# A change to a kernel

A Trainium2 kernel in raw Bass. Each change is traced through the code before it is run; then its result is given, and at the end why.

## The inputs

From the reference program:

~~~python
kernel_name = 'mk_seq_preln_d1_jaxref_r4_e8a406'
~~~

The reference program's inputs, by name, type and shape:

~~~text
L0_attn_residual: float32 [2, 2048, 256]
L0_attn_W_key: float32 [16, 256, 64]
L0_attn_W_query: float32 [16, 256, 64]
L0_attn_W_values: float32 [16, 256, 64]
L0_attn_W_output: float32 [16, 64, 256]
L0_attn_Bias_key: float32 [16, 64]
L0_attn_Bias_query: float32 [16, 64]
L0_attn_Bias_values: float32 [16, 64]
L0_attn_Bias_output: float32 [256]
L0_ffn_qweights: int32 [6, 256, 256]
L0_ffn_scales: float32 [6, 256, 16]
L0_ffn_biases: float32 [6, 256]
L0_ffn_lora_a: float32 [6, 32, 256]
L0_ffn_lora_b: float32 [6, 256, 32]
L0_ffn_ln_gamma: float32 [3, 256]
L0_ffn_ln_beta: float32 [3, 256]
~~~

## The kernel

This version passes the check below. Parts that the changes do not touch are left out, as marked.

~~~python
from contextlib import ExitStack
import numpy as np
import concourse.bass as bass
from concourse import mybir
F32 = mybir.dt.float32
F32R = mybir.dt.float32r
BF16 = mybir.dt.bfloat16
I32 = mybir.dt.int32
ALU = mybir.AluOpType
ACT = mybir.ActivationFunctionType
AX = mybir.AxisListType
P = 128
CH = 512
# ... lines 14 to 18 left out
START = 1
# ... lines 20 to 25 left out
def layernorm_and_weights(nc, x, qweights, scales, lora_a, lora_b, xnt, wt):
# ... lines 27 to 31 left out
    with ExitStack() as ctx:
        def sb(name, shape, dt=F32):
            return ctx.enter_context(nc.sbuf_tensor(name, shape, dt))
        sems = []
        def sem(name):
            sems.append(ctx.enter_context(nc.semaphore(name)))
            return sems[-1]
# ... lines 39 to 79 left out
        with nc.Block() as block:
# ... lines 81 to 114 left out
            def _(dve):
                dve.wait_ge(w_loaded, START + 64 * n_layers)
                nc.vector.tensor_scalar(w_unit[:, :, :, :], q_in[:, :, :, :], 1.0 / 7.5, -1.0,
                                        ALU.mult, ALU.add).then_inc(w_units, 1)
                dve.wait_ge(w_units, START + 1)
                nc.vector.tensor_tensor(
                    w_deq[:, :, :, :].rearrange("p l h (g e) -> p (l h g) e", e=16),
                    w_unit[:, :, :, :].rearrange("p l h (g e) -> p (l h g) e", e=16),
                    sc_in[:, :, :, :].rearrange("p l h g -> p (l h g)").unsqueeze(2).to_broadcast(
                        [P, n_layers * halves * groups, 16]), ALU.mult).then_inc(w_dequant, 1)
                with dve.Fori(0, n_chunks // 2) as i:
                    for b in range(2):
# ... lines 127 to 134 left out
                        nc.vector.tensor_scalar(var_eps[:, b], mv[:, b, :, 1], LN_EPS, None,
                                                ALU.add).then_inc(var_done, 1)
                        dve.wait_ge(rstd_done, START + 2 * i + b + 1)
                        dve.wait_ge(x_turned, START + 2 * i)
                        for t in range(4):
                            last = nc.vector.tensor_scalar(xn[:, b, t, :], x_in[:, b, t, :], mv[:, b, t, 0:1],
                                                           rstd[:, b, t:t + 1], ALU.subtract, ALU.mult)
# ... lines 142 to 183 left out
                    if l >= 2:
                        act.wait_ge(w_summed, START + l - 1)
                    nc.scalar.copy(lbt[:, l % 2], ps_b[0:R, 0:D]).then_inc(lbt_ready, 1)
                take_lora_b(0)
                for l in range(n_layers):
                    if l + 1 < n_layers:
                        take_lora_b(l + 1)
                    act.wait_ge(w_summed, START + l + 1)
                    nc.scalar.copy(w_t[:, l], ps_w[:, l % 2]).then_inc(wt_ready, 1)
                with act.Fori(0, n_chunks // 2) as i:
                    for b in range(2):
                        act.wait_ge(x_turned, START + 2 * i + b + 1)
                        act.wait_ge(xt_stored[b], START + 16 * i)
                        nc.scalar.copy(xt[:, b], ps_x[:, b]).then_inc(xt_ready, 1)
def tiles_of(group):
    order = [2, 3, 1, 0] if group == 3 else list(range(group + 1))
    out = []
    for chunk in order:
        for half in range(2):
            tile, at = [], 0
            for r in (2 * half, 2 * half + 1):
                q0 = 128 * r if chunk == group else 0
                w = CH - q0
                if at and at + w > CH:
                    at = CH
                tile.append((4 * chunk + r, q0, w, at))
                at += w
            out.append(tile)
    return out
GROUPS = [3, 2, 1, 0]
TILES = [(g, tile) for g in GROUPS for tile in tiles_of(g)]
NT = len(TILES)
FIRST_TILE = {g: min(t for t in range(NT) if TILES[t][0] == g) for g in GROUPS}
FIRST_USE = {c: min(t for t in range(NT) if TILES[t][1][0][0] // 4 == c) for c in GROUPS}
LAST_TILE = {g: max(t for t in range(NT) if TILES[t][0] == g) for g in GROUPS}
GAP = 2
SLOTS = 6 * NT
NP_SLOTS = 3
def pool_ops_before(t):
    n = 0
    for k in range(min(t, LAST_TILE[1] + 1)):
        n += 2 if k == FIRST_TILE[TILES[k][0]] else 4
    return n
POOL_OPS = pool_ops_before(NT)
def probs_slot(i, t):
    return (NT * i + t) % NP_SLOTS
MAX_UNITS = [(qb, u, min(CH, 128 * (qb + 1) - CH * u))
             for c in GROUPS for u in range(c, -1, -1) for qb in range(4 * c + 3, 4 * c - 1, -1)]
NMAX = len(MAX_UNITS)
NPROJ = 12
PROJ_CHUNKS = [3, 2, 1, 0]
PROJ_SLOT = [3 * u for u in range(NPROJ)]
MAX_AT = [11, 13, 15, 17, 19, 21, 25, 27, 29, 31, 33, 35, 38, 41, 44, 47, 50, 53, 56, 59, 61, 65, 68, 71, 75, 77, 80, 85,
          87, 89, 92, 95, 97, 99, 101, 104, 109, 111, 113, 115]
LAST_MAX = {c: max(v for v in range(NMAX) if MAX_UNITS[v][0] // 4 == c) for c in GROUPS}
HEAD = [slice(64 * h, 64 * h + 64) for h in range(2)]
# ... lines 240 to 246 stand in the diff
def values_pair(i, kind, c):
    return i if (kind, c) == ("vt", 0) else i + 1
def pair_of(i, kind, c):
    return i if kind == "den" else values_pair(i, kind, c)
BANKS = 3
def background(n_pairs_in_all):
    order = [("proj", 0, u) for u in range(NPROJ)] + [("max", 0, n) for n in range(NMAX)]
    order += [(kind, 0, c) for kind, c in FIN_FIRST]
    for i in range(n_pairs_in_all):
        for n in range(SLOTS + 1):
            if i + 1 < n_pairs_in_all:
                order += [("proj", i + 1, u) for u in range(NPROJ) if PROJ_SLOT[u] == n]
                order += [("max", i + 1, v) for v in range(NMAX) if MAX_AT[v] == n]
            order += [(kind, pair_of(i, kind, c), c) for kind, c, at in FIN
                      if at == n and pair_of(i, kind, c) < n_pairs_in_all]
    first, users, counts = {}, [], {"proj": 0, "max": 0, "fin": 0}
    for use in order:
        kind = use[0] if use[0] in counts else "fin"
        first[use] = len(users)
        for _ in range(2 if kind == "max" else 1):
            counts[kind] += 1
            users.append((kind, counts[kind]))
    return first, users
FIN_FIRST = [("mt", 3), ("mt", 2), ("mt", 1), ("mt", 0), ("vt", 3), ("vt", 2), ("vt", 1)]
NFIRST = len(FIN_FIRST)
def attention(nc, xnt, w_qkv, b_qkv, parts, max_kept, kept, inverses, ot):
    n_chunks, _, halves, _ = xnt.shape
    n_b = n_chunks // 4
    n_pairs = w_qkv[0].shape[0] // 2
    N = n_b * n_pairs
    S = 4 * CH
    with ExitStack() as ctx:
        def sb(name, shape, dt=F32):
            return ctx.enter_context(nc.sbuf_tensor(name, shape, dt))
        sems = []
        def sem(name):
            sems.append(ctx.enter_context(nc.semaphore(name)))
            return sems[-1]
        ident = sb("ident", [P, P])
        ident_bf = sb("ident_bf", [P, P], BF16)
        never_above = sb("never_above", [P, P], BF16)
        mask_q = sb("mask_q", [P, CH])
        ones64 = sb("ones64", [P, 64])
        ones_row = sb("ones_row", [P, CH], BF16)
        keys_after = sb("keys_after", [32, 4, 2, 16])
        masked_bias = sb("masked_bias", [P, 1])
        w_in = sb("w_in", [P, halves, 3, P])
        bias = sb("bias", [P, 3])
        xs = sb("xs", [P, 4, halves, CH])
        split = [sb(f"split{b}", [P, 4, CH], F32R) for b in range(2)]
        vt = sb("vt", [P, S])
        q_bf = sb("q_bf", [P, S], BF16)
        k_bf = sb("k_bf", [P, S], BF16)
        partial = sb("partial", [P, 2, 16, 5])
        neg_max = sb("neg_max", [P, 4, 8])
        rows = sb("rows", [40, 4, P], F32R)
        m_row, e8 = rows[0:8], rows[32:40].bitcast(F32)
        junk = sb("junk", [P, BANKS, CH], BF16)
        wait_here = sb("wait_here", [P, 4])
        qq = sb("qq", [P, 2, S], F32R)
        qm = sb("qm", [P, 2, S], F32R)
# ... lines 308 to 315 stand in the diff
        masked_den = sb("masked_den", [32, 2, 4, 2, 16])
        e0 = sb("e0", [P, 2, CH])
        masked_num = sb("masked_num", [P, CH])
        num = sb("num", [P, 2, CH])
        den_rows = sb("den_rows", [P, CH])
        den_sq = sb("den_sq", [32, 2, 16])
        total = sb("total", [32, 2, 16])
        inverse = sb("inverse", [32, 2, 16])
        scale = sb("scale", [P, 2, CH])
        o_out = sb("o_out", [P, 2, CH])
        ps_s = ctx.enter_context(nc.psum_tensor("ps_s", [P, 2, 2 * CH], F32))
        ps_bg = ctx.enter_context(nc.psum_tensor("ps_bg", [P, BANKS, CH], F32))
        ps_o = ctx.enter_context(nc.psum_tensor("ps_o", [P, CH], F32))
        place, users = background(N)
        zeroed = sem("zeroed")
        shaped = sem("shaped")
        set_up = sem("set_up")
        consts = sem("consts")
        counted = sem("counted")
        w_loaded = sem("w_loaded")
        xs_loaded = [sem(f"xs_loaded{c}") for c in range(4)]
        proj_done = sem("proj_done")
        hi_ready = sem("hi_ready")
        proj_read = sem("proj_read")
        bf_ready = sem("bf_ready")
        max_scores = sem("max_scores")
        max_read = sem("max_read")
        max_ready = sem("max_ready")
        split_kept = [sem(f"split_kept{b}") for b in range(2)]
        stack_in = [sem(f"stack_in{c}") for c in range(4)]
        row_in = [sem(f"row_in{c}") for c in range(4)]
        fin_written = sem("fin_written")
        fin_read = sem("fin_read")
        s_ready = sem("s_ready")
        p_ready = sem("p_ready")
        pv_done = sem("pv_done")
        added = sem("added")
        added_last = sem("added_last")
        sums_ready = sem("sums_ready")
        tail_ready = sem("tail_ready")
        after_ready = sem("after_ready")
        above_ready = sem("above_ready")
        row_kept = sem("row_kept")
        e_ready = sem("e_ready")
        e_kept = sem("e_kept")
        e_sq_in = sem("e_sq_in")
        e0_in = [sem(f"e0_in{b}") for b in range(2)]
        masked_den_ready = sem("masked_den_ready")
        masked_num_ready = sem("masked_num_ready")
        den_sq_in = sem("den_sq_in")
        total_ready = sem("total_ready")
        inverse_ready = sem("inverse_ready")
        inverse_kept = sem("inverse_kept")
        scale_in = [sem(f"scale_in{b}") for b in range(2)]
        num_ready = sem("num_ready")
        o_ready = sem("o_ready")
        o_stored = [sem(f"o_stored{b}") for b in range(2)]
        def cols(c):
            return slice(CH * c, CH * (c + 1))
        def fin_before(i, k):
            return NFIN * i + NFIRST + sum(pair_of(i, kind, c) < N for kind, c, at in FIN[:k])
        def fin_index(kind, c):
            return [e[:2] for e in FIN].index((kind, c))
        def bank(kind, j, n, h=0):
            return ps_bg[:, (place[kind, j, n] + h) % BANKS, :]
        def nth(i, group):
            return 4 * i + 3 - group
        start_counts(nc, sems)
        with nc.Block() as block:
            @block.sync
            def _(sp):
                def load_weights(j):
                    sp.wait_ge(proj_read, START + NPROJ * j)
                    pair = j % n_pairs
                    for m in range(3):
                        for s in range(halves):
                            sp.dma_start(w_in[:, s, m, :].rearrange("p (n h) -> p n h", n=2),
                                         w_qkv[m].rearrange("(a n) (s p) h -> a s p n h", n=2, p=P)[pair, s]
                                         ).then_inc(w_loaded, 16)
                        sp.dma_start(bias[:, m:m + 1],
                                     b_qkv[m].rearrange("(a n) (h o) -> a (n h) o", n=2, o=1)[pair]
                                     ).then_inc(w_loaded, 16)
                def load_x(batch, c):
                    sp.wait_ge(proj_done, START + NPROJ * n_pairs * batch)
                    sp.dma_start(xs[:, c], xnt[4 * batch + c]).then_inc(xs_loaded[c], 16)
                def keep_split(j, c):
                    k = PROJ_CHUNKS.index(c)
                    sp.wait_ge(proj_read, START + NPROJ * j + 3 * k + 2)
                    for h in range(2):
                        sp.dma_start(parts[j % 2, c].rearrange("z p h t -> h p z t")[h],
                                     split[k % 2][64 * h:64 * h + 64, :, :].bitcast(F32)).then_inc(split_kept[k % 2], 16)
                def install(j, c):
                    k = PROJ_CHUNKS.index(c)
                    sp.wait_ge(split_kept[k % 2], START + 64 * j + 32 * (k // 2 + 1))
                    of = parts[j % 2, c]
                    for dst, src in ((qq[:, :, cols(c)], of[0:2].rearrange("z p h t -> (z p) h t")),
                                     (kk[0:64, :, cols(c)], of[2]), (kk[64:128, :, cols(c)], of[2]),
                                     (qm[0:64, :, cols(c)], of[0]), (kl[0:64, :, cols(c)], of[3])):
                        sp.dma_start(dst.bitcast(F32), src).then_inc(stack_in[c], 16)
                def keep_max(j, c, written):
                    sp.wait_ge(fin_read, START + written)
                    sp.dma_start(max_kept[j % 2, c], m_row[:, c, :].bitcast(F32)).then_inc(row_kept, 16)
                def install_max(j, c):
                    sp.wait_ge(row_kept, START + 16 * (nth(j, c) + 1))
                    sp.dma_start(qm[64:65, :, cols(c)].bitcast(F32),
# ... lines 421 to 424 left out
                def keep_masked(j, c):
                    sp.wait_ge(e_ready, START + nth(j, c) + 1)
# ... lines 427 to 433 left out
                def spread_masked(i, c):
                    if nth(i, c) >= 2:
                        sp.wait_ge(masked_num_ready, START + nth(i, c) - 1)
                    for h in range(2):
                        sp.dma_start(e0[64 * h:64 * h + 64, c % 2, :],
                                     kept[i % 2, c, 4 * h:4 * h + 4].rearrange("r (o t) -> o (r t)", o=1).to_broadcast(
                                         [64, CH])).then_inc(e0_in[c % 2], 16)
                def take_den(i, c):
                    sp.wait_ge(fin_read, START + fin_before(i, fin_index("den", c)) + 1)
                    sp.wait_ge(inverse_ready, START + nth(i, c))
# ... lines 444 to 446 left out
                def put_inverse(i, c):
                    sp.wait_ge(inverse_ready, START + nth(i, c) + 1)
                    sp.dma_start(inverses[c % 2].rearrange("h (p e) -> p h e", e=16), inverse[:, :, :]
                                 ).then_inc(inverse_kept, 16)
                def spread_inverse(i, c):
                    sp.wait_ge(inverse_kept, START + 16 * (nth(i, c) + 1))
                    if nth(i, c) >= 2:
                        sp.wait_ge(o_ready, START + nth(i, c) - 1)
# ... lines 455 to 457 left out
                def store_heads(i, c):
                    sp.wait_ge(o_ready, START + nth(i, c) + 1)
# ... lines 460 to 467 left out
                for c in GROUPS:
# ... lines 469 to 474 left out
                for i in range(N):
                    more = i + 1 < N
# ... lines 477 to 498 left out
                    if i + 2 < N:
# ... lines 500 to 513 left out
                    if more:
                        install_max(i + 1, 3)
                    spread_masked(i, 0)
                    if more:
                        install_chunk(i + 1, 2)
                        keep_max(i + 1, 2, fin_before(i, fin_index("mt", 2)) + 1)
                        keep_masked(i + 1, 2)
                    take_den(i, 2)
                    if more:
                        install_max(i + 1, 2)
                    put_inverse(i, 2)
                    spread_inverse(i, 2)
                    if more:
                        install_chunk(i + 1, 1)
                    take_den(i, 1)
                    store_heads(i, 2)
                    if more:
                        keep_max(i + 1, 1, fin_before(i, fin_index("mt", 1)) + 1)
                        keep_masked(i + 1, 1)
                    put_inverse(i, 1)
                    if more:
                        install_max(i + 1, 1)
                        keep_max(i + 1, 0, fin_before(i, fin_index("mt", 0)) + 1)
                        keep_masked(i + 1, 0)
                spread_inverse(N - 1, 1)
                take_den(N - 1, 0)
                store_heads(N - 1, 1)
                put_inverse(N - 1, 0)
                spread_inverse(N - 1, 0)
                store_heads(N - 1, 0)
                for b in range(2):
                    sp.wait_ge(o_stored[b], START + 16 * 2 * N)
            @block.gpsimd
            def _(pool):
                g = nc.gpsimd
                for tile in (ident, ident_bf, never_above, mask_q):
                    g.memset(tile[:, :], 0.0).then_inc(zeroed, 1)
                pool.wait_ge(zeroed, START + 4)
                for tile in (ident, ident_bf):
                    g.affine_select(out=tile[:, :], in_=tile[:, :], compare_op=ALU.not_equal, fill=1.0,
                                    base=0, pattern=[[-1, P]], channel_multiplier=1).then_inc(shaped, 1)
                g.affine_select(out=never_above[:, :], in_=never_above[:, :], compare_op=ALU.is_ge, fill=NEVER,
                                base=0, pattern=[[1, P]], channel_multiplier=-1).then_inc(shaped, 1)
                tri = mask_q[:, CH - P:CH]
                g.affine_select(out=tri, in_=tri, compare_op=ALU.is_ge, fill=NEVER,
                                base=0, pattern=[[-1, P]], channel_multiplier=1).then_inc(shaped, 1)
                pool.wait_ge(counted, START + 1)
                for h in range(2):
                    col = partial[:, h, 15, 4:5]
                    g.affine_select(out=col, in_=col, compare_op=ALU.not_equal, fill=NEVER,
                                    base=-(P - 1), pattern=[[0, 1]], channel_multiplier=1).then_inc(shaped, 1)
                g.iota(keys_after[:, :, :, :], pattern=[[-CH, 4], [0, 2], [-1, 16]], base=S - 1,
                       channel_multiplier=-16, allow_small_or_imprecise_dtypes=True).then_inc(after_ready, 1)
                def masked_denominators(i):
                    pool.wait_ge(after_ready, START + 1)
                    pool.wait_ge(e_sq_in, START + 16 * (i + 1))
                    if i >= 2:
# ... lines 571 to 580 stand in the diff
                        if t == FIRST_TILE[group]:
                            if group == 1:
                                pool.wait_ge(fin_written, START + fin_before(i, fin_index("den", 3)) + 1)
                            else:
                                pool.wait_ge(fin_written, START + fin_before(i, 0))
                            for h in range(2):
                                pr = probs[h][:, probs_slot(i, t)]
                                g.tensor_tensor(acc[h][:, group % 2, :], pr[:, 0:CH], pr[:, CH:2 * CH], ALU.add).then_inc(added, 1)
                            n += 2
                            continue
                        for kb, q0, w, at in tile:
                            for h in range(2):
                                pool.wait_ge(added, START + POOL_OPS * i + n - 1)
# ... lines 594 to 600 stand in the diff
                    k = place[kind, j, n] + h
                    if k >= BANKS:
                        reader, count = users[k - BANKS]
                        pe.wait_ge({"proj": proj_read, "max": max_read, "fin": fin_read}[reader], START + count)
                def project(j, u):
                    c, m = PROJ_CHUNKS[u // 3], u % 3
                    if u == 0:
                        pe.wait_ge(w_loaded, START + 144 * (j + 1))
                    if m == 0:
                        pe.wait_ge(xs_loaded[c], START + 16 * (j // n_pairs + 1))
                    bank_read("proj", j, u)
                    for s in range(halves):
                        mm = pe.matmul(bank("proj", j, u), w_in[:, s, m, :], xs[:, c, s, :],
                                       start=(s == 0), stop=(s == halves - 1))
                    mm.then_inc(proj_done, 1)
                def max_unit(j, n):
                    qb, u, w = MAX_UNITS[n]
                    pe.wait_ge(bf_ready, START + 4 * j + PROJ_CHUNKS.index(u) + 1)
                    for h in range(2):
                        bank_read("max", j, n, h)
                        pe.matmul(bank("max", j, n, h)[:, 0:w], q_bf[HEAD[h], qb * P:(qb + 1) * P],
                                  k_bf[HEAD[h], CH * u:CH * u + w], start=True, stop=True).then_inc(max_scores, 1)
                def turn_max(j, c):
                    pe.wait_ge(max_ready, START + 4 * j + (3 - c) + 1)
                    bank_read("mt", j, c)
                    pe.matmul(bank("mt", j, c)[0:8, 0:P], neg_max[:, c, :], ident[:, :],
                              start=True, stop=True).then_inc(fin_written, 1)
                def turn_values(j, c):
                    bank_read("vt", j, c)
                    for r in range(4):
                        mm = pe.transpose(bank("vt", j, c)[:, r * P:(r + 1) * P], vt[:, CH * c + r * P:CH * c + (r + 1) * P],
                                          ident[:, :])
                    mm.then_inc(fin_written, 1)
                def denominators(i, group):
                    bank_read("den", i, group)
                    to = bank("den", i, group)
                    if group:
                        if i < N - 1:
                            pe.wait_ge(added, START + POOL_OPS * i + pool_ops_before(LAST_TILE[group] + 1))
                        else:
                            pe.wait_ge(added_last, START + pool_ops_before(LAST_TILE[group] + 1))
                        for h in range(2):
                            mm = pe.matmul(to[64 * h:64 * h + 64, :], ones64[:, :], acc[h][:, group % 2, :],
                                           start=True, stop=True, skip_group_check=True)
                    else:
                        for t in range(FIRST_TILE[0], NT):
                            for kb, q0, w, at in TILES[t][1]:
                                for h in range(2):
                                    mm = pe.matmul(to[64 * h:64 * h + 64, q0:q0 + w], ones64[:, :],
                                                   probs[h][:, probs_slot(i, t), at:at + w],
                                                   start=(kb == 0), stop=(kb == 3), skip_group_check=True)
                    mm.then_inc(fin_written, 1)
                def scores_wait(i, t, h):
                    group, tile = TILES[t]
                    if h == 0 and t == FIRST_TILE[group]:
                        pe.wait_ge(row_in[group], START + 16 * (i + 1))
                    if h == 0 and t == 0:
# ... lines 658 to 677 left out
                def weighted(i, t, n):
                    group, tile = TILES[t]
                    kb, q0, w, at = tile[n]
                    if n == 0:
                        pe.wait_ge(p_ready, START + 2 * NT * i + 2 * t + 2)
                        if t == FIRST_TILE[group]:
                            pe.wait_ge(num_ready, START + 4 * i + (3 - group))
                    first = t == FIRST_TILE[group] and n == 0
                    last = t == LAST_TILE[group] and n == 1
                    for h in range(2):
                        mm = pe.matmul(ps_o[64 * h:64 * h + 64, q0:q0 + w], v[:, kb, 64 * h:64 * h + 64],
# ... lines 689 to 692 left out
                def between(i, n):
                    for u in range(NPROJ):
                        if PROJ_SLOT[u] == n and i + 1 < N:
                            project(i + 1, u)
                    for u in range(NMAX):
                        if MAX_AT[u] == n and i + 1 < N:
                            max_unit(i + 1, u)
                    for k, (kind, c, at) in enumerate(FIN):
                        if at != n or pair_of(i, kind, c) >= N:
                            continue
                        if kind == "vt":
# ... lines 704 to 722 left out
                for i in range(N):
                    for t in range(NT):
                        ni, nt = (i, t + 1) if t < NT - 1 else (i + 1, 0)
                        for h in range(2):
                            if ni < N:
                                scores_wait(ni, nt, h)
                                pe.wait_ge(p_ready, START + 2 * NT * i + 2 * t + h + 1)
                            for n in range(2):
                                if ni < N:
# ... lines 732 to 738 left out
            def _(act):
# ... lines 740 to 749 left out
                def evacuate(j, kind, c, written):
                    act.wait_ge(fin_written, START + written)
                    if kind == "vt":
                        nc.scalar.copy(v[:, 4 * c:4 * c + 4, :].rearrange("p b h -> p (b h)"), bank("vt", j, c)
# ... lines 754 to 758 left out
                    else:
                        act.wait_ge(den_sq_in, START + 32 * nth(j, c))
                        nc.scalar.copy(den_rows[:, :], bank("den", j, c)).then_inc(fin_read, 1)
                def masked_weight(j, c, written):
# ... lines 763 to 766 left out
                    act.wait_ge(above_ready, START + nth(j, c) + 1)
# ... lines 768 to 775 left out
                for i in range(N):
                    for t in range(NT):
                        group, tile = TILES[t]
                        width = tile[1][3] + tile[1][2]
                        for h in range(2):
                            act.wait_ge(s_ready, START + 2 * NT * i + 2 * t + h + 1)
                            if h == 0:
                                user = NT * i + t - NP_SLOTS
                                if user >= 0:
                                    act.wait_ge(pv_done, START + user + 1)
                                    if user < NT * (N - 1):
                                        act.wait_ge(added, START + POOL_OPS * (user // NT) + pool_ops_before(user % NT + 1))
                                    else:
                                        act.wait_ge(added_last, START + pool_ops_before(user % NT + 1))
                                    if user % NT >= FIRST_TILE[0]:
                                        act.wait_ge(fin_written, START + fin_before(i, 0))
                            nc.scalar.activation(probs[h][:, probs_slot(i, t), 0:width], ps_s[:, h, 0:width], ACT.Exp,
                                                 scale=SCORE_SCALE).then_inc(p_ready, 1)
                        if i and t == 0:
                            evacuate(i - 1, "den", 0, fin_before(i, 0))
                        for n in range(6 * t, 6 * t + 6):
                            for u in range(NPROJ):
                                if PROJ_SLOT[u] == n and i + 1 < N:
                                    high(i + 1, u)
                            for k, (kind, c, at) in enumerate(FIN):
                                if at == n and pair_of(i, kind, c) < N:
                                    evacuate(pair_of(i, kind, c), kind, c, fin_before(i, k) + 1)
                evacuate(N - 1, "den", 0, fin_before(N - 1, NFIN))
            @block.vector
            def _(dve):
                e = nc.vector
                def low(j, u):
                    c, m = PROJ_CHUNKS[u // 3], u % 3
                    if m == 2:
                        dve.wait_ge(proj_done, START + NPROJ * j + u + 1)
                        e.tensor_scalar(vt[:, cols(c)], bank("proj", j, u), bias[:, 2:3], None,
                                        ALU.add).then_inc(proj_read, 1)
                        return
                    dve.wait_ge(hi_ready, START + 8 * j + 2 * (u // 3) + m + 1)
                    part = split[u // 3 % 2]
                    e.scalar_tensor_tensor(part[:, 2 * m + 1, :], bank("proj", j, u), bias[:, m:m + 1],
                                           part[:, 2 * m, :].bitcast(F32), ALU.add, ALU.subtract
                                           ).then_inc(proj_read, 1)
                    if m == 0:
                        e.tensor_copy(q_bf[:, cols(c)], part[:, 0, :].bitcast(F32))
                    else:
                        e.tensor_copy(k_bf[:, cols(c)], part[:, 2, :].bitcast(F32)).then_inc(bf_ready, 1)
                def take_max(j, n):
                    qb, u, w = MAX_UNITS[n]
                    c = qb // 4
                    for h in range(2):
                        of = bank("max", j, n, h)[:, 0:w]
                        k = (place["max", j, n] + h) % BANKS
                        to = partial[:, h, qb, u:u + 1]
                        dve.wait_ge(max_scores, START + 2 * (NMAX * j + n) + h + 1)
                        if u == c:
                            e.memset(wait_here[:, k:k + 1], 0.0)
                            e.tensor_tensor_reduce(junk[:, k, 0:w], of, mask_q[:, CH - w:CH], 1.0,
                                                   3 * NEVER, ALU.add, ALU.max, to).then_inc(max_read, 1)
                        else:
                            e.reduce_max(to, of, AX.X).then_inc(max_read, 1)
                    if n == LAST_MAX[c]:
                        dve.wait_ge(max_read, START + 2 * (NMAX * j + n + 1))
                        e.tensor_reduce(neg_max[:, c, :].rearrange("p (h r) -> p h r", h=2),
# ... lines 840 to 866 stand in the diff
                    dve.wait_ge(masked_den_ready, START + i + 1)
                    dve.wait_ge(inverse_ready, START + n)
                    e.tensor_tensor(total[:, :, :], den_sq[:, :, :], masked_den[:, i % 2, group], ALU.add
                                    ).then_inc(total_ready, 1)
                    dve.wait_ge(total_ready, START + n + 1)
                    dve.wait_ge(inverse_kept, START + 16 * n)
                    e.reciprocal(inverse[:, :, :], total[:, :, :]).then_inc(inverse_ready, 1)
                def normalise(i, group):
                    n = nth(i, group)
                    dve.wait_ge(scale_in[group % 2], START + 32 * (2 * i + (3 - group) // 2 + 1))
                    dve.wait_ge(num_ready, START + n + 1)
                    dve.wait_ge(o_stored[group % 2], START + 16 * (2 * i + (3 - group) // 2))
                    e.tensor_tensor(o_out[:, group % 2, :], num[:, group % 2, :], scale[:, group % 2, :], ALU.mult
                                    ).then_inc(o_ready, 1)
                def add_last(t):
                    group, tile = TILES[t]
                    n = pool_ops_before(t)
                    dve.wait_ge(p_ready, START + 2 * NT * (N - 1) + 2 * t + 2)
                    if t == FIRST_TILE[group]:
                        if group == 1:
                            dve.wait_ge(fin_written, START + fin_before(N - 1, fin_index("den", 3)) + 1)
                        else:
                            dve.wait_ge(fin_written, START + fin_before(N - 1, 0))
                        for h in range(2):
                            pr = probs[h][:, probs_slot(N - 1, t)]
                            e.tensor_tensor(acc[h][:, group % 2, :], pr[:, 0:CH], pr[:, CH:2 * CH], ALU.add
                                            ).then_inc(added_last, 1)
                        return
                    for kb, q0, w, at in tile:
                        for h in range(2):
                            dve.wait_ge(added_last, START + n - 1)
                            e.tensor_tensor(acc[h][:, group % 2, q0:q0 + w], acc[h][:, group % 2, q0:q0 + w],
                                            probs[h][:, probs_slot(N - 1, t), at:at + w], ALU.add
                                            ).then_inc(added_last, 1)
                            n += 1
                e.memset(partial[:, :, :, 0:4], 3 * NEVER)
                e.memset(partial[:, :, :, 4:5], MASKED_RAW)
                e.memset(ones_row[:, :], 1.0).then_inc(counted, 1)
# ... lines 905 to 911 stand in the diff
                dve.wait_ge(shaped, START + 6)
                e.memset(kl[64:65, :, :].bitcast(F32), 1.0).then_inc(consts, 1)
                dve.wait_ge(consts, START + 1)
                dve.wait_ge(w_loaded, START + 144)
                for u in range(NPROJ):
                    low(0, u)
                for n in range(NMAX):
                    take_max(0, n)
                for c in (3, 2, 1):
                    scan(0, c)
                for i in range(N):
                    for n in range(SLOTS + 1):
                        for g in (1, 0):
                            if i and n == INVERT_SLOT[g] - SLOTS:
                                invert(i - 1, g)
# ... lines 927 to 934 stand in the diff
                            if PROJ_SLOT[u] == n and i + 1 < N:
                                low(i + 1, u)
                        for u in range(NMAX):
                            if MAX_AT[u] == n and i + 1 < N:
                                take_max(i + 1, u)
                        for k, (kind, c, at) in enumerate(FIN):
                            if at == n and kind == "vt" and values_pair(i, kind, c) < N:
                                scan(values_pair(i, kind, c), c)
                        if i == N - 1 and n % 6 == 1 and n // 6 <= LAST_TILE[1]:
                            add_last(n // 6)
                        for g in GROUPS:
                            if n == INVERT_SLOT[g]:
                                invert(i, g)
                            if n == NORMAL_SLOT[g]:
                                normalise(i, g)
                normalise(N - 1, 1)
                invert(N - 1, 0)
                normalise(N - 1, 0)
LANES = 4
def feed_forward(nc, x, ot, wt, w_out, b_out, biases, gamma, beta, out):
    n_chunks = x.shape[0]
    D = w_out.shape[1]
    halves = D // P
    n_pairs = w_out.shape[0] // P
    n_blk = gamma.shape[0]
    n_rounds = n_chunks // 2
    with ExitStack() as ctx:
        def sb(name, shape, dt=F32):
            return ctx.enter_context(nc.sbuf_tensor(name, shape, dt))
        sems = []
        def sem(name):
            sems.append(ctx.enter_context(nc.semaphore(name)))
            return sems[-1]
        ident = sb("c_ident", [P, P])
        minus_half = sb("c_minus_half", [P, 4])
        wo = sb("c_wo", [P, n_pairs, D])
        w = sb("c_w", [P, 2 * n_blk, halves, D])
        b_out_row = sb("c_b_out_row", [P, D])
        b1_row = sb("c_b1_row", [P, n_blk, D])
        b2 = sb("c_b2", [P, n_blk, halves])
        ga = sb("c_ga", [P, n_blk, halves])
        be = sb("c_be", [P, n_blk, halves])
        o_in = [sb(f"c_o_in{b}", [P, n_pairs, CH]) for b in range(2)]
        x_in = [sb(f"c_x_in{b}", [P, 4, D]) for b in range(2)]
        x1 = [sb(f"c_x1{L}", [P, 4, D]) for L in range(LANES)]
        y = [sb(f"c_y{L}", [P, 4, D]) for L in range(LANES)]
        z = [sb(f"c_z{L}", [P, 4, D]) for L in range(LANES)]
        ht = [sb(f"c_ht{L}", [P, halves, CH]) for L in range(LANES)]
        yt = [sb(f"c_yt{L}", [P, halves, CH]) for L in range(LANES)]
        stats = [sb(f"c_stats{L}", [P, 4, 6]) for L in range(LANES)]
        mv = [sb(f"c_mv{L}", [P, 4, 2]) for L in range(LANES)]
        var_eps = [sb(f"c_var{L}", [P, 4]) for L in range(LANES)]
        rstd = [sb(f"c_rstd{L}", [P, 4]) for L in range(LANES)]
        ps = [ctx.enter_context(nc.psum_tensor(f"c_ps{L}", [P, 2, CH], F32)) for L in range(LANES)]
        ps_y = [ps[L][:, :, :].rearrange("p b (t d) -> p (b t) d", d=D) for L in range(LANES)]
        wait_here = sb("c_wait_here", [P, 1])
        zeroed = sem("c_zeroed")
# ... lines 992 to 1022 left out
        with nc.Block() as block:
# ... lines 1024 to 1054 left out
            def _(pool):
# ... lines 1056 to 1061 left out
                def add_bias(g):
                    b = g % 2
                    pool.wait_ge(x_loaded[b], START + 16 * (g // 2 + 1))
                    nc.gpsimd.tensor_tensor(x_in[b][:, :, :], x_in[b][:, :, :],
                                            b_out_row[:, :].unsqueeze(1).to_broadcast([P, 4, D]),
                                            ALU.add).then_inc(xb_ready[b], 1)
# ... lines 1068 to 1202 left out
            def _(dve):
                e = nc.vector
                def normalised(g, k, src):
# ... lines 1206 to 1215 left out
                    e.tensor_scalar(var_eps[L][:, :], mv[L][:, :, 1], LN_EPS, None, ALU.add).then_inc(var_done[L], 1)
                def scaled(g, k, src):
# ... lines 1218 to 1221 left out
                    for t in range(4):
                        a = e.tensor_scalar(z[L][:, t, :], src[:, t, :], mv[L][:, t, 0:1], rstd[L][:, t:t + 1],
                                            ALU.subtract, ALU.mult)
                    a.then_inc(z_ready[L], 1)
                def take_heads(g):
# ... lines 1227 to 1229 left out
                    e.tensor_tensor(x1[L][:, :, :], ps_y[L], x_in[b][:, :, :], ALU.add).then_inc(y_taken[L], 1)
                    normalised(g, 0, x1[L])
                def take_first(g, k):
# ... lines 1233 to 1236 left out
                    e.tensor_tensor(y[L][:, :, :], ps_y[L], b1_row[:, k, :].unsqueeze(1).to_broadcast([P, 4, D]),
                                    ALU.add).then_inc(y_taken[L], 1)
                    normalised(g, k + 1, y[L])
                def take_second(g, k):
                    L = g % LANES
                    dve.wait_ge(h_summed[L], START + n_blk * (g // LANES) + k + 1)
                    for s in range(halves):
                        a = e.scalar_tensor_tensor(ht[L][:, s, :], ps[L][:, s, :], b2[:, k, s:s + 1],
                                                   ht[L][:, s, :], ALU.add, ALU.add)
                    a.then_inc(h_ready[L], 1)
                def finish(g):
# ... lines 1248 to 1250 left out
                    e.tensor_tensor(y[L][:, :, :], ps_y[L], x1[L][:, :, :], ALU.add).then_inc(y_taken[L], 1)
# ... lines 1252 to 1275 left out
def program(nc, residual, w_key, w_query, w_values, w_output, b_key, b_query, b_values, b_output,
            qweights, scales, biases, lora_a, lora_b, ln_gamma, ln_beta, out):
    B, S, D = residual.shape
    n_heads, _, H = w_key.shape
    n_chunks = B * S // CH
# ... lines 1281 to 1285 left out
    x = residual.rearrange("b (c t p) d -> (b c) p t d", c=S // CH, p=P)
    y = out.rearrange("b (c t p) d -> (b c) p t d", c=S // CH, p=P)
# ... lines 1288 to 1313 left out
~~~

## The check

Each version is built for the chip and then run in the instruction-level simulator with its race detector on. The run must end, and the outputs must be finite and agree with the reference within bounds. A version can fail by a data race, a semaphore race, a deadlock, NaN or inf, wrong values, a read of memory that it has not written, or a refusal by the build. The simulator fills memory that was never written with NaN and refuses most reads of bytes that still belong to an earlier tile.

## Change 1, to the kernel above

~~~diff
--- before.py
+++ after.py
@@ -240,7 +240,7 @@
 FIN = [("vt", 0, 3), ("vt", 3, 50), ("den", 3, 60), ("mt", 3, 72), ("vt", 2, 86), ("mt", 2, 96), ("den", 2, 98),
        ("den", 1, 110), ("vt", 1, 113), ("mt", 1, 114), ("mt", 0, 119), ("den", 0, SLOTS)]
 NFIN = len(FIN)
-MASKED_SLOT = {3: 30, 2: 68, 1: 101, 0: 118}
+MASKED_TILE = {3: 5, 2: 11, 1: 16, 0: 18}
 MASKED_DEN_TILE = 6
 INVERT_SLOT = {3: 68, 2: 106, 1: 118, 0: SLOTS + 8}
 NORMAL_SLOT = {3: 77, 2: 115, 1: SLOTS + 7, 0: SLOTS + 17}
@@ -308,8 +308,7 @@
         kk = sb("kk", [P, 2, S], F32R)
         kl = sb("kl", [P, 2, S], F32R)
         v = sb("v", [P, 16, P])
-        v_sum = sb("v_sum", [P, S])
-        v_tail = sb("v_tail", [P, 5])
+        v_from = sb("v_from", [P, 4, CH + 1])
         probs = [sb(f"probs{h}", [P, NP_SLOTS, 2 * CH]) for h in range(2)]
         acc = [sb(f"acc{h}", [P, 2, CH]) for h in range(2)]
         e_sq = sb("e_sq", [32, 4, 2, 16])
@@ -571,10 +570,20 @@
                         pool.wait_ge(total_ready, START + 4 * (i - 1))
                     g.tensor_tensor(masked_den[:, i % 2], e_sq[:, :, :, :], keys_after[:, :, :, :],
                                     ALU.mult).then_inc(masked_den_ready, 1)
+                def masked_part(i, group):
+                    n = nth(i, group)
+                    pool.wait_ge(e0_in[group % 2], START + 32 * (2 * i + (3 - group) // 2 + 1))
+                    pool.wait_ge(sums_ready, START + 4 * i + (3 - group) + 1)
+                    pool.wait_ge(num_ready, START + n)
+                    g.tensor_tensor(masked_num[:, :], v_from[:, group, 1:CH + 1],
+                                    e0[:, group % 2, :], ALU.mult).then_inc(masked_num_ready, 1)
                 for i in range(N - 1):
                     n = 0
                     for t in range(LAST_TILE[1] + 1):
                         group, tile = TILES[t]
+                        for c in (3, 2, 1):
+                            if t == MASKED_TILE[c]:
+                                masked_part(i, c)
                         if t == MASKED_DEN_TILE:
                             masked_denominators(i)
                         pool.wait_ge(p_ready, START + 2 * NT * i + 2 * t + 2)
@@ -594,7 +603,10 @@
                                 g.tensor_tensor(acc[h][:, group % 2, q0:q0 + w], acc[h][:, group % 2, q0:q0 + w],
                                                 probs[h][:, probs_slot(i, t), at:at + w], ALU.add).then_inc(added, 1)
                                 n += 1
+                    masked_part(i, 0)
                 masked_denominators(N - 1)
+                for c in GROUPS:
+                    masked_part(N - 1, c)
             @block.tensor
             def _(pe):
                 def bank_read(kind, j, n, h=0):
@@ -840,27 +852,20 @@
                                         partial[:, :, 4 * c:4 * c + 4, :], AX.X, ALU.max,
                                         negate=True).then_inc(max_ready, 1)
                 def scan(j, c):
-                    e.tensor_tensor_scan(out=v_sum[:, cols(c)], data0=ones_row[:, :], data1=vt[:, cols(c)],
-                                         initial=0.0, op0=ALU.mult, op1=ALU.add).then_inc(sums_ready, 1)
-                    dve.wait_ge(sums_ready, START + 4 * j + (3 - c) + 1)
                     if c < 3:
-                        dve.wait_ge(tail_ready, START + 4 * j + (3 - c))
-                    e.tensor_tensor(v_tail[:, c:c + 1], v_tail[:, c + 1:c + 2], v_sum[:, CH * c + CH - 1:CH * c + CH],
-                                    ALU.add).then_inc(tail_ready, 1)
-                def masked_part(i, group):
-                    n = nth(i, group)
-                    dve.wait_ge(e0_in[group % 2], START + 32 * (2 * i + (3 - group) // 2 + 1))
-                    dve.wait_ge(tail_ready, START + 4 * (i + 1))
-                    dve.wait_ge(num_ready, START + n)
-                    e.scalar_tensor_tensor(masked_num[:, :], v_sum[:, cols(group)], v_tail[:, group:group + 1],
-                                           e0[:, group % 2, :], ALU.subtract, ALU.mult).then_inc(masked_num_ready, 1)
+                        dve.wait_ge(sums_ready, START + 4 * j + (3 - c))
+                        e.tensor_copy(v_from[:, c, CH:CH + 1], v_from[:, c + 1, 0:1]).then_inc(tail_ready, 1)
+                        dve.wait_ge(tail_ready, START + 3 * j + (3 - c))
+                    e.tensor_tensor_scan(out=v_from[:, c, 0:CH][:, ::-1], data0=ones_row[:, :],
+                                         data1=vt[:, cols(c)][:, ::-1], initial=v_from[:, c, CH:CH + 1],
+                                         op0=ALU.mult, op1=ALU.add).then_inc(sums_ready, 1)
                 def take_numerator(i, group):
                     n = nth(i, group)
                     dve.wait_ge(pv_done, START + NT * i + LAST_TILE[group] + 1)
                     dve.wait_ge(masked_num_ready, START + n + 1)
                     if n >= 2:
                         dve.wait_ge(o_ready, START + n - 1)
-                    e.tensor_tensor(num[:, group % 2, :], ps_o[:, :], masked_num[:, :], ALU.subtract).then_inc(num_ready, 1)
+                    e.tensor_tensor(num[:, group % 2, :], ps_o[:, :], masked_num[:, :], ALU.add).then_inc(num_ready, 1)
                 def invert(i, group):
                     n = nth(i, group)
                     dve.wait_ge(den_sq_in, START + 32 * (n + 1))
@@ -905,7 +910,7 @@
                 e.memset(qm[64:128, :, :].bitcast(F32), 0.0)
                 e.memset(kl[64:128, :, :].bitcast(F32), 0.0)
                 e.memset(ones64[:, :], 1.0)
-                e.memset(v_tail[:, :], 0.0)
+                e.memset(v_from[:, 3, CH:CH + 1], 0.0)
                 e.memset(masked_bias[:, :], MASKED)
                 e.memset(neg_max[:, :, :], 0.0).then_inc(set_up, 1)
                 dve.wait_ge(set_up, START + 1)
@@ -927,8 +932,6 @@
                             if i and n == NORMAL_SLOT[g] - SLOTS:
                                 normalise(i - 1, g)
                         for g in GROUPS:
-                            if n == MASKED_SLOT[g]:
-                                masked_part(i, g)
                             if n == 6 * (LAST_TILE[g] + 1):
                                 take_numerator(i, g)
                         for u in range(NPROJ):
~~~

### Trace

1. Hunks in order.
   - `MASKED_SLOT` becomes `MASKED_TILE`, so the schedule of the masked part is in tiles.
   - `v_sum` [P,2048] and `v_tail` [P,5] become `v_from` [P,4,513], fp32.
   - On the pool: a new `masked_part`, called at tiles 5, 11 and 16, after each pair's loop, and four times for pair N-1. It touches `masked_num`, `v_from`, `e0`, `e0_in`, `sums_ready`, `num_ready`, `masked_num_ready`.
   - On the vector engine: `scan` turned into a suffix sum, `tail_ready` now three per pair, the old `masked_part` removed, `take_numerator` changed from SUBTRACT to ADD.
   - The memset of `v_tail` becomes a memset of `v_from[:, 3, CH]`. The `MASKED_SLOT` calls are gone.

2. Space. Before, 8192 + 20 bytes per partition. After, 4*513*4 = 8208. There is no growth.

3. Are the values right? Old: `v_sum[q] - v_tail[g]`, where `v_tail[g]` holds the totals of chunks g and later. That is minus the sum over keys after q, and the numerator subtracted it. New: the reversed scan has first output out[511] = initial + v[511], and then out[k] = v[k] + out[k+1]. The initial value is column 512, a copy of `v_from[c+1, 0]`. Query q reads `1:CH+1`, so column q+1: the sum over keys strictly after q. At q = 511 it reads column 512, the later chunks; for chunk 3 that is the memset 0.0. The sign is positive and the numerator adds. The algebra agrees, and it drops a cancellation.

4. Who writes column 512 before its first read? For c = 3 the memset precedes `neg_max ... then_inc(set_up, 1)` and `dve.wait_ge(set_up, START + 1)`, the place `v_tail` had. For c < 3 the copy increments `tail_ready`, and the scan waits `START + 3 * j + (3 - c)`. For j=0 the values are 1, 2, 3; for j=1 they are 4, 5, 6. Exactly three copies per pair give those counts. The copy reads `v_from[c+1, 0]`, the last element its scan writes, after `sums_ready` START+4j+(3-c): 1, 2, 3 for j=0 and 5, 6, 7 for j=1. The scans run (0,3),(0,2),(0,1), then (0,0) at slot 0, (1,3) at slot 50, (1,2) at 86, (1,1) at 113. The counts follow that order. The Trainium skill (VectorE) says the drain does not make a same-engine read-after-write safe; both such reads carry a semaphore here.

5. Is the pool ordered after both writers? It waits `sums_ready` START+4i+(3-group)+1, the scan of that chunk. The copy or memset of column 512 completed before that scan was released. Read-after-write holds for all 513 columns.

6. Can the next pair's scan overwrite `v_from` while the pool still reads it? Scan (i+1,3) is at slot 50; `take_numerator(i,3)` is at 6*(7+1) = 48 and waits `masked_num_ready` START+4i+1. Group 2: LAST_TILE 13, numerator at 84, copy and scan at 86. Group 1: LAST_TILE 17, numerator at 108, scan at 113. Group 0: numerator at 120, and the loop includes slot 120; scan (i+1,0) is at slot 0 of the next trip. Each overwrite follows a vector wait on the reader's increment.

7. `masked_num`: the pool rewrites it after `num_ready` START+n, the previous numerator's completion. `num_ready` rises once per numerator in group order, so n = 4i+3-group is exact. `e0[c % 2]`: `spread_masked` waits `masked_num_ready` START+nth-1. For (i,1), nth = 4i+2, so it waits 4i+1, the part of group 3 that read the same half. For (i,0) it waits 4i+2, the part of group 2. Both still refer to the instruction that reads `e0`, now on the pool. After `start_counts`, `masked_num_ready` has only the pool as incrementer; `sums_ready` and `tail_ready` have only the vector engine.

8. Can the pool's new blocking waits form a cycle? Tile 5, group 3: needs numerator (i-1,0) at vector slot 120 of the previous trip, which needs the pool's part (i-1,0), already done. Tile 11, group 2: needs numerator (i,3) at slot 48, which needs `pv_done` of tile 7 and the part from tile 5. Activation of tile 7 needs pool additions only through tile 4. Tile 16, group 1: needs numerator (i,2) at slot 84. Before it stand `invert(i,3)` at 68, whose denominator needs additions through tile 7 and `masked_den_ready` from tile 6, and `normalise` at 77. All are earlier than pool tile 16. After tile 17, group 0: needs numerator (i,1) at 108, which follows `invert(i,2)` at 106; its denominator needs additions through tile 13.

9. SP side of that: `spread_masked(i, 0)` stands before `take_den(i, 2)` and needs only `masked_num_ready` 4i+2, from tile 11. `take_den(i, 1)` comes after it, so the addition of tile 17 is not needed to reach it. The next pair's activation at tile 3 needs the pool's first additions of pair i+1, behind part (i,0), whose needs are all in pair i. No cycle in the printed lines.

10. Pair N-1: the pool does `masked_denominators(N-1)` first, waiting `e_sq_in` 16N and `total_ready` 4(N-2), reached by `invert(N-3,0)` at slot 8 of pair N-2. Then parts 3, 2, 1, 0. Could SP place the `e_sq` load after `spread_masked(N-1, 1)`, which waits for part (N-1,3)? Those SP lines are left out. In the printed part only group 0's spread appears, late in the iteration. `add_last` is on the vector engine, so the pool is free to serve each numerator; numerator (N-1,3) at slot 48 needs part 3, and part 2 needs that numerator. The chain alternates without a loop.

11. Operand legality. The pool's product has three SBUF operands in fp32 of shape [128,512]; no PSUM is touched, as the Trainium skill's PSUM page requires of GpSimd. The scan's output and `data1` use step -1 in the free dimension, dim 0 stays the partition, and the two SBUF tensors start in partition 0. `initial` is a [P,1] fp32 pointer scalar, a form the vector page describes. The scan writes columns 0 to 511 and reads 512, so it does not overlap. Whether the slicing accepts `[:, ::-1]` is the one builder question; the Trainium skill does not say, and step ±1 is a form it names for operands.

12. Other readers of `v_sum`, `v_tail` or `tail_ready` in the left-out lines cannot be excluded, but every printed use is converted. `vt` is still overwritten by `low` on the same engine as the scans; chunk 0's scan at slot 0 precedes its `low` at slot 33.

13. Weighing: no fault follows from the printed lines. The riskiest new access is the pool's read of `v_from` against the next pair's scan, closed by `dve.wait_ge(masked_num_ready, START + n + 1)` in `take_numerator`, two slots ahead for group 3. The remaining risks are the reversed slices at build time and the hidden SP order for pair N-1. The forecast is a pass.

Verdict before the run: it passes the check (chance of passing: 82 in 100).

### Result

The version passed the check. It also gave the right result on a Trainium2 chip.

## Why change 1 passed

A near version failed with a data race:

~~~text
RaceCondition: Single-core race (core 0)
READ(v_from) without proper synchronization with prior op WRITE(v_from) which is DVE instruction #413, but this READ is only synchronized with DVE instructions through #409.
[cut]
~~~

From that version to this one:

~~~diff
--- before.py
+++ after.py
@@ -309,5 +309,5 @@
         kl = sb("kl", [P, 2, S], F32R)
         v = sb("v", [P, 16, P])
-        v_from = sb("v_from", [P, S + 1])
+        v_from = sb("v_from", [P, 4, CH + 1])
         probs = [sb(f"probs{h}", [P, NP_SLOTS, 2 * CH]) for h in range(2)]
         acc = [sb(f"acc{h}", [P, 2, CH]) for h in range(2)]
@@ -352,4 +352,5 @@
         added_last = sem("added_last")
         sums_ready = sem("sums_ready")
+        tail_ready = sem("tail_ready")
         after_ready = sem("after_ready")
         above_ready = sem("above_ready")
@@ -575,5 +576,5 @@
                     pool.wait_ge(sums_ready, START + 4 * i + (3 - group) + 1)
                     pool.wait_ge(num_ready, START + n)
-                    g.tensor_tensor(masked_num[:, :], v_from[:, CH * group + 1:CH * (group + 1) + 1],
+                    g.tensor_tensor(masked_num[:, :], v_from[:, group, 1:CH + 1],
                                     e0[:, group % 2, :], ALU.mult).then_inc(masked_num_ready, 1)
                 for i in range(N - 1):
@@ -854,8 +855,9 @@
                     if c < 3:
                         dve.wait_ge(sums_ready, START + 4 * j + (3 - c))
-                    e.tensor_tensor_scan(out=v_from[:, cols(c)][:, ::-1], data0=ones_row[:, :],
-                                         data1=vt[:, cols(c)][:, ::-1],
-                                         initial=v_from[:, CH * (c + 1):CH * (c + 1) + 1], op0=ALU.mult, op1=ALU.add
-                                         ).then_inc(sums_ready, 1)
+                        e.tensor_copy(v_from[:, c, CH:CH + 1], v_from[:, c + 1, 0:1]).then_inc(tail_ready, 1)
+                        dve.wait_ge(tail_ready, START + 3 * j + (3 - c))
+                    e.tensor_tensor_scan(out=v_from[:, c, 0:CH][:, ::-1], data0=ones_row[:, :],
+                                         data1=vt[:, cols(c)][:, ::-1], initial=v_from[:, c, CH:CH + 1],
+                                         op0=ALU.mult, op1=ALU.add).then_inc(sums_ready, 1)
                 def take_numerator(i, group):
                     n = nth(i, group)
@@ -909,5 +911,5 @@
                 e.memset(kl[64:128, :, :].bitcast(F32), 0.0)
                 e.memset(ones64[:, :], 1.0)
-                e.memset(v_from[:, S:S + 1], 0.0)
+                e.memset(v_from[:, 3, CH:CH + 1], 0.0)
                 e.memset(masked_bias[:, :], MASKED)
                 e.memset(neg_max[:, :, :], 0.0).then_inc(set_up, 1)
~~~

The tightest place is the last column of each pool read. For query 511, `masked_part` needs the sum over the later chunks.

In the near version, `v_from[:, CH * group + 1:CH * (group + 1) + 1]` took that value from column 0 of chunk group+1. The vector engine rewrites that chunk for the next pair too early:
- Scan (i+1,3) at slot 50 rewrites column 1536. The pool's part (i,2) still needs it, and nothing on the vector engine waits for that part before the numerator at slot 84.
- Group 1 has the same fault (86 before 108), and so has group 0 (113 before 120).

For group 1 the pool's waits reach the vector engine only through `num_ready` 4i+2, the numerator at slot 84. This fits the message: a read of `v_from` synchronized through DVE #409, the numerator at slot 84, not with the write #413, the scan at 86. The exact pair is likely group 1's (86 before 108); the message does not name it.

Here `e.tensor_copy(v_from[:, c, CH:CH + 1], v_from[:, c + 1, 0:1])` gives each chunk its own boundary column. It is rewritten only at 86, 113 and slot 3 of the next trip. Each follows that chunk's numerator, which waits `masked_num_ready, START + n + 1`. The deciding rule comes from the code: a rewrite must be ordered after its reader on another engine, here by a wait. The earlier kernel had the reader on the vector queue and boundary totals in a separate `v_tail`.

The trace in hindsight. Steps 4, 6 and 12 put the scan of chunk 0 at slot 0. `FIN` holds `("vt", 0, 3)`, which is chunk 0 at slot 3. The order they argue from still holds, since slot 3 of the next trip follows slot 120 and precedes slot 33. Step 6 decided it: it ran each chunk's copy and scan against that chunk's numerator (48 before 50, 84 before 86, 108 before 113, 120 before slot 3 of the next trip), and step 5 had covered all 513 columns. It did not spell out that the separate boundary column is what makes this hold, though it counted the copy with the scan.

Step 10 left the SP order for the last pair open, and step 12 left hidden users of the removed names open; both rested on left-out lines. Step 11 left the reversed slices open. The pass settles that the build accepts them, and the correct chip run shows the whole kernel working there.

To carry over. When a reader moves to another engine and its slice extends one element into a neighbouring chunk, check when that neighbour is next rewritten, and not only the reader's own chunk.
